# A change to a kernel

A Trainium2 kernel in raw Bass. Each change is traced through the code before it is run; then its result is given, and at the end why.

## The inputs

From the reference program:

~~~python
kernel_name = 'mk_gnn_resnorm_d1_gnn_r32_1f46d2'
_drawn_inputs = setup_inputs
def setup_inputs(seed: int=0):
    np.random.seed(seed)
    _w = jnp.asarray
    def _rec_inputs():
        import jax
        import jax.numpy as jnp
        _gk = jax.random.key(seed)
        x = -0.0003713 + 1 * jax.random.normal(jax.random.fold_in(_gk, 1), (50000, 128), jnp.float32)
        _s = jax.random.randint(jax.random.fold_in(_gk, 2), (25000,), 0, 50000, jnp.int32)
        _d = jax.random.randint(jax.random.fold_in(_gk, 3), (25000,), 0, 50000, jnp.int32)
        _loop = jnp.arange(50000, dtype=jnp.int32)
        src = jnp.concatenate([_s, _d, _loop])
        dst = jnp.concatenate([_d, _s, _loop])
        _o = jnp.argsort(dst, stable=True)
        src = src[_o]
        dst = dst[_o]
        return (x, src, dst)
    x, src, dst = _rec_inputs()
    def _L0_gnn_setup():
        import jax, jax.numpy as jnp
        import numpy as np
        NUM_NODES = 3125
        NUM_EDGES = 50000
        IN_DIM = 128
        OUT_DIM = 128
        key = jax.random.key(seed)
        k_x, k_e, k_ws, k_bs, k_wn, k_bn = jax.random.split(key, 6)
        bound = 1.0 / np.sqrt(IN_DIM)
        return {'x': jax.random.normal(k_x, (NUM_NODES, IN_DIM), dtype=jnp.float32), 'W_self': jax.random.uniform(k_ws, (OUT_DIM, IN_DIM), jnp.float32, -bound, bound), 'b_self': jax.random.uniform(k_bs, (OUT_DIM,), jnp.float32, -bound, bound), 'W_neigh': jax.random.uniform(k_wn, (OUT_DIM, IN_DIM), jnp.float32, -bound, bound), 'b_neigh': jax.random.uniform(k_bn, (OUT_DIM,), jnp.float32, -bound, bound), 'edge_index': jax.random.randint(k_e, (2, NUM_EDGES), 0, NUM_NODES, dtype=jnp.int64)}
    _L0_gnn_all = _L0_gnn_setup()
    _L0_gnn_in = {k: v for k, v in _L0_gnn_all.items() if k in ('W_self', 'b_self', 'W_neigh', 'b_neigh')}
    del _L0_gnn_all
    return {'x': x, 'src': src, 'dst': dst, 'L0_gnn_W_self': _L0_gnn_in['W_self'], 'L0_gnn_b_self': _L0_gnn_in['b_self'], 'L0_gnn_W_neigh': _L0_gnn_in['W_neigh'], 'L0_gnn_b_neigh': _L0_gnn_in['b_neigh']}
def setup_inputs(seed=0):
    import zlib
    import numpy as np
    out = dict(_drawn_inputs(seed))
    spreads = {}
    factors = {}
    for name, (base, spread) in spreads.items():
        noise = np.random.default_rng([zlib.crc32(name.encode()), seed]).standard_normal(out[name].shape)
        drawn = base * np.exp(spread * noise) if base else spread * noise
        out[name] = jnp.asarray(drawn.astype(out[name].dtype))
    for name, factor in factors.items():
        out[name] = (out[name] * factor).astype(out[name].dtype)
    return out
~~~

## The kernel

This version passes the check below. Parts that the changes do not touch are left out, as marked.

~~~python
import numpy as np
import concourse.bass as bass
from concourse import mybir
from contextlib import ExitStack
FP32 = mybir.dt.float32
BF16 = mybir.dt.bfloat16
INT32 = mybir.dt.int32
ALU = mybir.AluOpType
ACT = mybir.ActivationFunctionType
AXIS_X = mybir.AxisListType.X
P = 128
NODES, DIM, EDGES = 50000, 128, 100000
EPS = 1e-5
EDGE_ROWS = 125
EDGE_COLS = EDGES // EDGE_ROWS
BLOCK = 200
BLOCKS = EDGES // BLOCK
BLOCKS_PER_ROW = EDGE_COLS // BLOCK
# ... lines 19 to 22 left out
COLUMNS = 4
SPREAD = 99
ENTRIES = SPREAD * COLUMNS
WINDOW = 312
SHIFT_BITS = 8
# ... lines 28 to 33 stand in the diff
DEEP = 4
# ... lines 35 to 38 left out
PICK_AT = (0, 192, 472)
PICK = 800
LONGEST = WINDOW - P
LAP = 4096
# ... lines 43 to 48 left out
RING = 84
GATHER_SEMS = 8
SUM_BANKS = 3
LOAD = 4
GEN_EDGES = 125
# ... lines 54 to 60 left out
        def sb(name, shape, dtype=FP32):
            return ctx.enter_context(nc.sbuf_tensor(name, shape, dtype))
        def sem(name):
            return ctx.enter_context(nc.semaphore(name))
# ... lines 65 to 81 left out
def build_constants(nc, sb, sem, w_self, b_self, w_neigh, b_neigh):
    k = Constants()
# ... lines 84 to 90 stand in the diff
    k.wn = sb("wn", [P, DIM])
    k.wsum = sb("wsum", [P, DIM])
# ... lines 93 to 96 left out
    k.bs_row = sb("bs_row", [1, DIM])
    k.bn_row = sb("bn_row", [1, DIM])
    k.bias_row = sb("bias_row", [1, 2, DIM])
    k.bias_rest = sb("bias_rest", [1, 2, 2, DIM])
    k.bias_part = sb("bias_part", [1, 3, 2, DIM], BF16)
    k.bias = sb("bias", [BIAS_ROWS, TRIO, DIM], BF16)
    k.row0 = sb("row0", [P, P])
    k.is_row0 = sb("is_row0", [P, 1])
# ... lines 105 to 108 left out
def return_sems(k, sem):
    k.iotas = sem("iotas")
    k.weights_landed = sem("weights_landed")
    k.bn_landed = sem("bn_landed")
    k.consts_made = sem("consts_made")
    k.weights_turned = sem("weights_turned")
    k.weights_copied = sem("weights_copied")
    k.parts_made = sem("parts_made")
    k.parts_landed = sem("parts_landed")
def build_common_case(nc, ctx, k, x, src, dst, out):
    def sb(name, shape, dtype=FP32):
        return ctx.enter_context(nc.sbuf_tensor(name, shape, dtype))
    def sem(name):
        return ctx.enter_context(nc.semaphore(name))
# ... lines 123 to 160 stand in the diff
    chunk_dst = sb("chunk_dst", [P, ENTRIES])
    first_node = sb("first_node", [P, ENTRIES])
    local = sb("local", [P, ENTRIES])
# ... lines 164 to 170 stand in the diff
    expected = sb("expected", [1, TRIOS])
# ... lines 172 to 186 left out
    minus_mean = [sb(f"minus_mean{i}", [P, TRIO]) for i in range(DEEP)]
# ... lines 188 to 211 stand in the diff
    firsts_spread = sem("firsts_spread")
# ... lines 213 to 250 left out
    cleared_at = {lap_read_by(lap): lap for lap in range(LAPS - 1)}
# ... lines 252 to 270 stand in the diff
                sp.dma_start(x_in[tau % DEEP][0:tiles_of(tau)[1], 0:tiles_of(tau)[0], :], rows_of(x, tau)).then_inc(x_landed[tau % DEEP], 16)
# ... lines 272 to 277 left out
            def store_degrees(part, j0, j1):
                sp.wait_ge(degrees_done, part)
                for j in range(j0, j1):
                    sp.dma_start(degrees_dram[j * SPREAD * PARTS:(j + 1) * SPREAD * PARTS, :].rearrange("(p a) n -> p a n", a=PARTS),
                                 degrees[:, j, :].unsqueeze(1).to_broadcast([SPREAD, PARTS, P])).then_inc(degrees_stored, 16)
                sp.wait_ge(degrees_stored, 16 * j1)
            def store(tau):
                tiles, rows = tiles_of(tau)
                sp.wait_ge(result_done, tau + 1)
# ... lines 287 to 300 stand in the diff
                sp.dma_start(k.bias[TRIO * PARTS:BIAS_ROWS, q, :], k.bias_part[:, :, 1, :]).then_inc(k.parts_landed, 16)
# ... lines 302 to 314 left out
            for i in range(DEEP):
# ... lines 316 to 361 stand in the diff
                    pool.wait_ge(gathered[tau % GATHER_SEMS], gathers_upto(tau - GATHER_SEMS))
                if c >= RING:
                    pool.wait_ge(triples_summed, (c - RING) // TRIO + 2)
                nc.gpsimd.indirect_dma_start(ring[:, c % RING, :], None, x,
                                             bass.IndirectOffsetOnAxis(ap=chunk_src[:, c:c + 1], axis=0)
# ... lines 367 to 377 left out
        def _(dve):
            chain = [0]
            def link(ins):
                chain[0] += 1
# ... lines 382 to 509 stand in the diff
                dve.wait_ge(firsts_spread, part)
                link(v.tensor_copy(first_node[:, c0:c1], list_bank[:, 0:c1 - c0]))
                v.tensor_copy(offset_all[:, t0:t1], first_node[0:1, c0:c1:TRIO])
                v.tensor_tensor(carry[:, carry0:carry1], chunk_dst[:, carry0 * TRIO + TRIO - 1:carry1 * TRIO:TRIO],
                                first_node[:, (carry0 + 1) * TRIO:carry1 * TRIO + 1:TRIO], ALU.is_equal)
                link(v.tensor_tensor(local[:, c0:c1].rearrange("p (t q) -> p t q", q=TRIO),
                                     chunk_dst[:, c0:c1].rearrange("p (t q) -> p t q", q=TRIO),
                                     first_node[:, c0:c1:TRIO].unsqueeze(2).to_broadcast([P, t1 - t0, TRIO]), ALU.subtract))
# ... lines 518 to 527 stand in the diff
                dve.wait_ge(fields_turned, part)
                v.tensor_copy(chunk_src[:, c0:c1], list_bank[:, 0:c1 - c0]).then_inc(chunks_known, 1)
                v.tensor_copy(chunk_dst[:, c0:c1], list_bank[:, c1 - c0:2 * (c1 - c0)]).then_inc(chunks_known, 1)
# ... lines 531 to 536 stand in the diff
                firsts = first_node[0:1, 0:TRIOS * TRIO + 1]
                starts = firsts[:, 0:TRIOS * TRIO:TRIO]
                link(v.tensor_tensor(gap[:], firsts[:, 1:CHUNKS + 1], firsts[:, 0:CHUNKS], ALU.subtract))
                count(0, gap[:], LONGEST, ALU.is_gt)
                link(v.tensor_tensor(gap[:, 0:TRIOS - 1], firsts[:, 1:(TRIOS - 1) * TRIO:TRIO], starts[:, 0:TRIOS - 1], ALU.subtract))
                count(1, gap[:, 0:TRIOS - 1], SPANS[1][0], ALU.is_lt)
# ... lines 543 to 556 left out
                v.reduce_sum(checks[0:SPREAD, 3:4], kept_in_tile[:], AXIS_X).then_inc(checks_done, 1)
# ... lines 558 to 563 left out
            def build_picks(tau):
                if tau >= DEEP:
                    dve.wait_ge(triples_summed, tau - DEEP + 1)
                for c in chunks_of(tau):
                    q = c % TRIO
                    lo, hi = SPANS[q]
                    ins = v.tensor_scalar(pick[tau % DEEP][:, PICK_AT[q]:PICK_AT[q] + hi - lo], columns[:, lo:hi],
                                          local[:, c:c + 1], None, ALU.is_equal)
                ins.then_inc(pick_built, 1)
            def residual(tau):
# ... lines 574 to 578 left out
                v.scalar_tensor_tensor(y[tau % DEEP][0:rows, 0:tiles, :],
                                       h_bank[b][0:rows, 0:tiles * DIM].rearrange("p (q d) -> p q d", q=tiles), 0.0,
                                       x_in[tau % DEEP][0:rows, 0:tiles, :], ALU.max, ALU.add).then_inc(y_done, 1)
# ... lines 582 to 588 left out
            def statistics(tau):
# ... lines 590 to 592 left out
                for q in range(tiles):
                    ins = v.bn_stats(stats[b][0:rows, q, :], y[b][0:rows, q, :])
                ins.then_inc(stats_done, 1)
            def aggregate(tau):
# ... lines 597 to 599 left out
                for q in range(tiles):
                    ins = v.bn_aggr(mean_var[b][0:rows, q, :], stats[b][0:rows, q, :])
                ins.then_inc(mean_var_done, 1)
# ... lines 603 to 607 left out
            def scale_mean(tau):
# ... lines 609 to 611 left out
                v.scalar_tensor_tensor(minus_mean[b][0:rows, 0:tiles], mean_var[b][0:rows, 0:tiles, 0], -1.0,
                                       rstd[b][0:rows, 0:tiles], ALU.mult, ALU.mult).then_inc(norm_ready, 1)
            def later_lists(t):
# ... lines 615 to 629 left out
                    degrees_end(1, 2)
# ... lines 631 to 639 stand in the diff
                    degrees_start(2, COLUMNS)
# ... lines 641 to 654 stand in the diff
# ... lines 655 to 658 left out
            degrees_bits(0, 1, range(6, SHIFT_BITS))
# ... lines 660 to 681 left out
# ... lines 682 to 691 stand in the diff
            def turn_x(tau):
# ... lines 693 to 697 left out
                for q in range(tiles):
                    ins = nc.tensor.transpose(xt_bank[b][:, q * P:q * P + rows], x_in[tau % DEEP][0:rows, q, :], k.identity[0:rows, 0:rows])
                ins.then_inc(xt_turned, 1)
            def sum_chunks(tau):
# ... lines 702 to 709 left out
                for c in chunks:
                    q = c % TRIO
                    lo, hi = SPANS[q]
                    ins = mm(sums[:, lo:hi], ring[:, c % RING, :], pick[tau % DEEP][:, PICK_AT[q]:PICK_AT[q] + hi - lo],
                             start=(tau == 0 and q == 0), stop=(c == chunks[-1]), skip_group_check=True)
                ins.then_inc(triples_summed, 1)
            def products(tau):
# ... lines 717 to 726 left out
                for q in range(tiles):
                    h = h_bank[b][0:rows, q * DIM:q * DIM + DIM]
                    at = (tau * TRIO + q) * P % LAP
                    mm(h, x_t[b][:, q, 0:rows], k.wsum_t[:], start=False, stop=False)
                    ins = mm(h, sums_t[:, at:at + rows], k.wn_t[:], start=False, stop=(q == tiles - 1))
                ins.then_inc(h_done, 1)
            def turn_lists(part, j0, j1):
                pe.wait_ge(fields_done, part)
                for a in range(2):
                    for j in range(j0, j1):
                        at = (a * (j1 - j0) + j - j0) * SPREAD
                        ins = nc.tensor.transpose(list_bank[:, at:at + SPREAD], pair_value[:, a, j, :], k.identity[0:SPREAD, 0:SPREAD])
                ins.then_inc(fields_turned, 1)
            def spread_firsts(part, j0, j1):
                pe.wait_ge(chunks_known, 2 * part)
                mm(list_bank[:, 0:(j1 - j0) * SPREAD], k.row0[:], chunk_dst[:, j0 * SPREAD:j1 * SPREAD],
                   start=True, stop=True).then_inc(firsts_spread, 1)
            def later_lists(t):
                if t == 11:
                    turn_lists(2, 1, 2)
                if t == 13:
                    spread_firsts(2, 1, 2)
                if t == 39:
                    turn_lists(3, 2, COLUMNS)
                if t == 41:
                    spread_firsts(3, 2, COLUMNS)
            pe.wait_ge(k.weights_copied, 3)
            pe.wait_ge(k.parts_landed, 16 * 2 * TRIO)
            turn_lists(1, 0, 1)
            spread_firsts(1, 0, 1)
            turn_x(0)
            summed = 0
            for t in range(TRIOS):
# ... lines 760 to 767 left out
            mm(list_bank[0:1, 0:4], k.ones[:, 0:1], checks[:], start=True, stop=True).then_inc(checks_summed, 1)
        @block_.scalar
        def _(act):
            for i, w_t in enumerate((k.ws_t, k.wn_t, k.wsum_t)):
                act.wait_ge(k.weights_turned, i + 1)
                nc.scalar.copy(w_t[:], bank[3 + i][:, 0:P]).then_inc(k.weights_copied, 1)
# ... lines 774 to 780 left out
            def place_sums(tau):
                if tau % LOAD == 0:
                    load_offsets(tau)
                at = act.snap(held[tau % LOAD], min_val=0, max_val=LAP - 1)
# ... lines 785 to 797 left out
                nc.scalar.copy(sums_t[:, bass.ds(at, SPAN)], sum_bank[tau % SUM_BANKS][:, 0:SPAN]).then_inc(sums_placed, 1)
# ... lines 799 to 813 left out
            def normalise(tau):
# ... lines 815 to 819 left out
                for q in range(tiles):
                    ins = nc.scalar.activation(result[b][0:rows, q, :], y[b][0:rows, q, :], ACT.Identity,
                                               bias=minus_mean[b][0:rows, q:q + 1], scale=rstd[b][0:rows, q:q + 1])
                ins.then_inc(result_done, 1)
# ... lines 824 to 835 left out
def build_general_case(nc, ctx, k, x, src, dst, out):
    ROW = DIM + 4
    def sb(name, shape, dtype=FP32):
        return ctx.enter_context(nc.sbuf_tensor(name, shape, dtype))
    def sem(name):
        return ctx.enter_context(nc.semaphore(name))
# ... lines 842 to 905 left out
    with nc.Block() as block:
        @block.sync
        def _(sp):
            def program(sp):
                sp.dma_start(bs[:], k.inputs[1].rearrange("(a d) -> a d", a=1).partition_broadcast(P)).then_inc(bs_landed, 16)
# ... lines 911 to 914 left out
                with sp.Fori(0, GEN_STEPS, 1) as s:
                    edges = bass.ds(s * GEN_EDGES, GEN_EDGES)
                    sp.dma_start(dst_line[:], dst[edges].rearrange("(a e) -> a e", a=1).partition_broadcast(GEN_EDGES)).then_inc(step_landed, 16)
                    sp.dma_start(dst_own[:], dst[edges].rearrange("(e a) -> e a", a=1)).then_inc(step_landed, 16)
                    sp.dma_start(src_own[:], src[edges].rearrange("(e a) -> e a", a=1)).then_inc(step_landed, 16)
# ... lines 920 to 955 left out
                    def link(ins):
                        links[0] += 1
                        ins.then_inc(order, 1)
                        dve.wait_ge(order, s * EDGE_LINKS + links[0])
# ... lines 960 to 978 left out
                    def link(ins):
                        links[0] += 1
                        ins.then_inc(order, 1)
                        dve.wait_ge(order, n * TILE_LINKS + (GEN_STEPS * EDGE_LINKS + links[0]))
# ... lines 983 to 995 left out
        def _(pe):
            def program(pe):
                mm = nc.tensor.matmul
# ... lines 999 to 1038 left out
~~~

## The check

Each version is built for the chip and then run in the instruction-level simulator with its race detector on. The run must end, and the outputs must be finite and agree with the reference within bounds. A version can fail by a data race, a semaphore race, a deadlock, NaN or inf, wrong values, a read of memory that it has not written, or a refusal by the build. The simulator fills memory that was never written with NaN and refuses most reads of bytes that still belong to an earlier tile. The race detector takes semaphore waits and drains, with what follows from them, as order. Queue order serves between TensorE's matmuls and transposes, except in the row-tile case below; on another engine it does not order a compute instruction's write after an earlier compute instruction's read, whatever the distance. It also counts as data races, when nothing orders them, two engines on one PSUM bank and 32-partition quadrant, reads included; two matmuls from different row tiles of one tiling mode into one bank and quadrant; and two Pool instructions in which different Q7 cores both read or both write the same 16 partitions, the cores being counted from each operand's start partition. A wait on an engine's compute instruction covers its earlier compute instructions. Most reads of SBUF or PSUM bytes last written under another tensor's name are refused, padding included.

## Change 1, to the kernel above

~~~diff
--- before.py
+++ after.py
@@ -28,6 +28,7 @@
 HIGH_BITS = -(1 << 16)
 PAD = 400
 NO_NODE = 65535
+AT_ONCE = 2
 TRIO = 3
 TRIOS = -(-TILES // TRIO)
 FIRST_TRIOS = SPREAD // TRIO
@@ -84,7 +85,6 @@
     k.column = sb("column", [P, P])
     k.partition = sb("partition", [P, 1])
     k.identity = sb("identity", [P, P])
-    k.before = sb("before", [P, P])
     k.ones = sb("ones", [P, 1])
     k.eps = sb("eps", [P, 1])
     k.ws = sb("ws", [P, DIM])
@@ -123,38 +123,39 @@
     def scratch(name, shape, dtype):
         return nc.dram_tensor(name, shape, dtype, kind="Internal").ap()
     w_self, b_self, w_neigh, b_neigh = k.inputs
-    words_padded = scratch("words_padded", (EDGES + PAD, 1), INT32)
-    kept_upto_dram = scratch("kept_upto_dram", (BLOCKS, BLOCK), FP32)
-    ends_dram = scratch("ends_dram", (1, EDGE_ROWS * 2 * BLOCKS_PER_ROW), FP32)
+    src_padded = scratch("src_padded", (EDGES + PAD, 1), INT32)
+    dst_padded = scratch("dst_padded", (EDGES + PAD, 1), INT32)
     degrees_dram = scratch("degrees_dram", (ENTRIES * PARTS, P), BF16)
     edge_src = sb("edge_src", [EDGE_ROWS, EDGE_COLS], INT32)
     edge_dst = sb("edge_dst", [EDGE_ROWS, EDGE_COLS + 1], INT32)
     flag_a = sb("flag_a", [EDGE_ROWS, EDGE_COLS])
     flag_b = sb("flag_b", [EDGE_ROWS, EDGE_COLS])
-    kept_upto = sb("kept_upto", [EDGE_ROWS, EDGE_COLS])
-    dst_if_kept = sb("dst_if_kept", [EDGE_ROWS, EDGE_COLS], INT32)
-    edge_words = sb("edge_words", [EDGE_ROWS, EDGE_COLS], INT32)
-    pad_words = sb("pad_words", [1, PAD], INT32)
-    rows_before = sb("rows_before", [EDGE_ROWS, 1])
-    ends = sb("ends", [EDGE_ROWS, 2, BLOCKS_PER_ROW])
-    all_ends = sb("all_ends", [SPREAD, EDGE_ROWS, 2, BLOCKS_PER_ROW])
-    below = [sb(f"below{j}", [SPREAD, EDGE_ROWS * BLOCKS_PER_ROW]) for j in range(COLUMNS)]
+    pads = sb("pads", [1, 2, PAD], INT32)
+    end_dst = sb("end_dst", [1, BLOCKS], INT32)
+    end_at = sb("end_at", [1, BLOCKS])
+    ends = sb("ends", [1, 2, BLOCKS])
+    ones_row = sb("ones_row", [1, P])
+    below = [sb(f"below{j}", [SPREAD, BLOCKS]) for j in range(COLUMNS)]
+    dst_ahead = sb("dst_ahead", [SPREAD, COLUMNS, BLOCK])
+    rank_bound = sb("rank_bound", [SPREAD, COLUMNS])
     limit = sb("limit", [SPREAD, COLUMNS])
     counts = sb("counts", [SPREAD, 2, COLUMNS])
     block = sb("block", [SPREAD, 2, COLUMNS])
     block_index = sb("block_index", [SPREAD, 2, COLUMNS], INT32)
     in_block = sb("in_block", [SPREAD, 2, COLUMNS])
-    kept_block = sb("kept_block", [SPREAD, COLUMNS, BLOCK])
-    dst_block = sb("dst_block", [SPREAD, COLUMNS, BLOCK], INT32)
+    dst_block = sb("dst_block", [SPREAD, 2, COLUMNS, BLOCK], INT32)
     place = sb("place", [SPREAD, 2, COLUMNS])
     place_index = sb("place_index", [SPREAD, 2, COLUMNS], INT32)
     checks = sb("checks", [P, 4])
     check_sums = sb("check_sums", [1, 4])
     check_all = sb("check_all", [1, 1])
-    window = [sb(f"window{i}", [SPREAD, COLUMNS, WINDOW], INT32) for i in range(2)]
-    low = sb("low", [SPREAD, COLUMNS, WINDOW], INT32)
-    moves = sb("moves", [SPREAD, COLUMNS, WINDOW], INT32)
-    first_low = sb("first_low", [SPREAD, COLUMNS])
+    src_window = sb("src_window", [SPREAD, COLUMNS, WINDOW], INT32)
+    dst_window = sb("dst_window", [SPREAD, COLUMNS, WINDOW + 1], INT32)
+    tile_dst = sb("tile_dst", [SPREAD, COLUMNS, WINDOW + 1], INT32)
+    words = [sb(f"words{i}", [SPREAD, AT_ONCE, WINDOW], INT32) for i in range(2)]
+    flag = sb("flag", [SPREAD, AT_ONCE, WINDOW])
+    moves = sb("moves", [SPREAD, AT_ONCE, WINDOW], INT32)
+    first_dst = sb("first_dst", [SPREAD, COLUMNS])
     pair_field = sb("pair_field", [SPREAD, 2, COLUMNS, P], INT32)
     pair_value = sb("pair_value", [SPREAD, 2, COLUMNS, P])
     chunk_src = sb("chunk_src", [P, ENTRIES], INT32)
@@ -164,7 +165,6 @@
     carry = sb("carry", [P, TRIOS])
     offset_all = sb("offset_all", [1, ENTRIES // TRIO], INT32)
     offsets = sb("offsets", [1, ENTRIES // TRIO + LOAD], INT32)
-    tile_window = [sb(f"tile_window{i}", [SPREAD, COLUMNS, WINDOW], INT32) for i in range(2)]
     raw_at = sb("raw_at", [SPREAD, WINDOW])
     kept_in_tile = sb("kept_in_tile", [SPREAD, COLUMNS])
     degrees = sb("degrees", [SPREAD, COLUMNS, P], BF16)
@@ -188,24 +188,20 @@
     result = [sb(f"result{i}", [P, TRIO, DIM]) for i in range(DEEP)]
     bank = [ctx.enter_context(nc.psum_tensor(f"bank{i}", [P, 512], FP32)) for i in range(8)]
     sum_bank, xt_bank, h_bank, list_bank = bank[0:3], bank[3:5], bank[5:7], bank[7]
+    ends_bank = bank[0:2]
     edges_landed = sem("edges_landed")
     next_landed = sem("next_landed")
     next_set = sem("next_set")
     pads_set = sem("pads_set")
     padded_stored = sem("padded_stored")
-    row_counts = sem("row_counts")
-    rows_summed = sem("rows_summed")
-    upto_done = sem("upto_done")
-    upto_stored = sem("upto_stored")
-    ends_done = sem("ends_done")
-    ends_stored = sem("ends_stored")
     ends_landed = sem("ends_landed")
+    ends_known = sem("ends_known")
+    ends_spread = sem("ends_spread")
     blocks_found = sem("blocks_found")
     block_landed = [sem(f"block_landed{i}") for i in range(2 * COLUMNS)]
     places_found = sem("places_found")
     window_landed = [sem(f"window_landed{i}") for i in range(COLUMNS)]
     tile_window_landed = [sem(f"tile_window_landed{i}") for i in range(COLUMNS)]
-    words_done = sem("words_done")
     fields_done = sem("fields_done")
     fields_turned = sem("fields_turned")
     chunks_known = sem("chunks_known")
@@ -252,19 +248,19 @@
     with nc.Block() as block_:
         @block_.sync
         def _(sp):
-            sp.dma_start(edge_src[:], src.rearrange("(p e) -> p e", p=EDGE_ROWS)).then_inc(edges_landed, 16)
-            sp.dma_start(edge_dst[:, 0:EDGE_COLS], dst.rearrange("(p e) -> p e", p=EDGE_ROWS)).then_inc(edges_landed, 16)
-            sp.wait_ge(next_set, 1)
-            sp.dma_start(edge_dst[0:EDGE_ROWS - 1, EDGE_COLS:EDGE_COLS + 1],
-                         dst.rearrange("(p e) -> p e", p=EDGE_ROWS)[1:EDGE_ROWS, 0:1],
-                         allow_slow_non_contiguous=True).then_inc(next_landed, 16)
+            sp.dma_start(end_dst[:], dst.rearrange("(b e) -> b e", e=BLOCK)[:, BLOCK - 1:BLOCK].rearrange("b o -> o b"),
+                         allow_slow_non_contiguous=True).then_inc(ends_landed, 16)
+            for padded, edges in ((dst_padded, dst), (src_padded, src)):
+                sp.dma_start(padded[0:EDGES, :].rearrange("(p e) o -> p (e o)", p=EDGE_ROWS),
+                             edges.rearrange("(p e) -> p e", p=EDGE_ROWS)).then_inc(padded_stored, 16)
+            sp.wait_ge(pads_set, 2)
+            for a, padded in enumerate((src_padded, dst_padded)):
+                sp.dma_start(padded[EDGES:EDGES + PAD, :].rearrange("e o -> o e"), pads[:, a, :]).then_inc(padded_stored, 16)
             sp.dma_start(k.ws[:], w_self).then_inc(k.weights_landed, 16)
             sp.dma_start(k.wn[:], w_neigh).then_inc(k.weights_landed, 16)
             sp.dma_start(k.bs_row[:], b_self.rearrange("(a d) -> a d", a=1)).then_inc(k.weights_landed, 16)
             sp.dma_start(k.bn_row[:], b_neigh.rearrange("(a d) -> a d", a=1)).then_inc(k.weights_landed, 16)
             sp.dma_start(k.bn[:], b_neigh.rearrange("(a d) -> a d", a=1).partition_broadcast(P)).then_inc(k.bn_landed, 16)
-            sp.wait_ge(pads_set, 1)
-            sp.dma_start(words_padded[EDGES:EDGES + PAD, :].rearrange("e o -> o e"), pad_words[:]).then_inc(padded_stored, 16)
             def load_x(tau):
                 if tau >= DEEP:
                     sp.wait_ge(y_done, tau - DEEP + 1)
@@ -287,14 +283,12 @@
                 sp.dma_start(rows_of(out, tau), result[tau % DEEP][0:rows, 0:tiles, :]).then_inc(stored[tau % DEEP], 16)
             for tau in range(DEEP):
                 load_x(tau)
-            sp.wait_ge(ends_done, 1)
-            sp.dma_start(ends_dram[0, :].rearrange("(p w) -> p w", p=EDGE_ROWS), ends[:].rearrange("p a b -> p (a b)")).then_inc(ends_stored, 16)
-            sp.wait_ge(upto_done, 1)
-            sp.dma_start(kept_upto_dram.rearrange("(p b) e -> p (b e)", p=EDGE_ROWS), kept_upto[:]).then_inc(upto_stored, 16)
-            sp.wait_ge(ends_stored, 16)
-            sp.dma_start(all_ends[:].rearrange("p a b c -> p (a b c)"), ends_dram.partition_broadcast(SPREAD)).then_inc(ends_landed, 16)
-            sp.wait_ge(words_done, 1)
-            sp.dma_start(words_padded[0:EDGES, :].rearrange("(p e) o -> p (e o)", p=EDGE_ROWS), edge_words[:]).then_inc(padded_stored, 16)
+            sp.dma_start(edge_src[:], src.rearrange("(p e) -> p e", p=EDGE_ROWS)).then_inc(edges_landed, 16)
+            sp.dma_start(edge_dst[:, 0:EDGE_COLS], dst.rearrange("(p e) -> p e", p=EDGE_ROWS)).then_inc(edges_landed, 16)
+            sp.wait_ge(next_set, 1)
+            sp.dma_start(edge_dst[0:EDGE_ROWS - 1, EDGE_COLS:EDGE_COLS + 1],
+                         dst.rearrange("(p e) -> p e", p=EDGE_ROWS)[1:EDGE_ROWS, 0:1],
+                         allow_slow_non_contiguous=True).then_inc(next_landed, 16)
             sp.wait_ge(k.parts_made, 3)
             for q in range(TRIO):
                 sp.dma_start(k.bias[q * PARTS:(q + 1) * PARTS, q, :], k.bias_part[:, :, 0, :]).then_inc(k.parts_landed, 16)
@@ -316,46 +310,46 @@
                 sp.wait_ge(stored[i], 16 * len(range(i, TRIOS, DEEP)))
         @block_.gpsimd
         def _(pool):
-            def iota(out_, pattern, multiplier):
-                return nc.gpsimd.iota(out_, pattern, base=0, channel_multiplier=multiplier, allow_small_or_imprecise_dtypes=True)
+            def iota(out_, pattern, multiplier, base=0):
+                return nc.gpsimd.iota(out_, pattern, base=base, channel_multiplier=multiplier, allow_small_or_imprecise_dtypes=True)
+            iota(end_at[:], [[BLOCK, BLOCKS]], 0, BLOCK - 1).then_inc(k.iotas, 1)
+            iota(limit[:], [[P * SPREAD, COLUMNS]], P).then_inc(k.iotas, 1)
             iota(k.column[:], [[1, P]], 0).then_inc(k.iotas, 1)
             iota(k.partition[:], [[1, 1]], 1).then_inc(k.iotas, 1)
-            iota(limit[:], [[P * SPREAD, COLUMNS]], P).then_inc(k.iotas, 1)
+            iota(raw_at[:], [[1, WINDOW]], 0).then_inc(k.iotas, 1)
             iota(columns[:], [[1, SPAN]], 0).then_inc(k.iotas, 1)
-            iota(raw_at[:], [[1, WINDOW]], 0).then_inc(k.iotas, 1)
             iota(expected[:], [[TRIO * P, TRIOS]], 0).then_inc(k.iotas, 1)
             nc.gpsimd.memset(sums_t[:, 0:MARGIN], 0.0).then_inc(sums_cleared, 1)
             nc.gpsimd.memset(sums_t[:, LAP:LAP + MARGIN], 0.0).then_inc(sums_cleared, 1)
-            pool.wait_ge(upto_stored, 16)
-            def load_kept_blocks(js):
+            def load_blocks(a, js):
                 for j in js:
-                    nc.gpsimd.indirect_dma_start(kept_block[:, j, :], None, kept_upto_dram,
-                                                 bass.IndirectOffsetOnAxis(ap=block_index[:, 0, j:j + 1], axis=0)
-                                                 ).then_inc(block_landed[j], 16)
+                    nc.gpsimd.indirect_dma_start(dst_block[:, a, j, :], None, dst.rearrange("(b e) -> b e", e=BLOCK),
+                                                 bass.IndirectOffsetOnAxis(ap=block_index[:, a, j:j + 1], axis=0)
+                                                 ).then_inc(block_landed[a * COLUMNS + j], 16)
             def load_windows(js):
                 for j in js:
-                    nc.gpsimd.indirect_dma_start(window[0][:, j, :], None, words_padded,
-                                                 bass.IndirectOffsetOnAxis(ap=place_index[:, 0, j:j + 1], axis=0)
-                                                 ).then_inc(window_landed[j], 16)
+                    for mine, padded in ((dst_window, dst_padded), (src_window, src_padded)):
+                        nc.gpsimd.indirect_dma_start(mine[:, j, :], None, padded,
+                                                     bass.IndirectOffsetOnAxis(ap=place_index[:, 0, j:j + 1], axis=0)
+                                                     ).then_inc(window_landed[j], 16)
+            def load_tile_windows(js):
+                for j in js:
+                    nc.gpsimd.indirect_dma_start(tile_dst[:, j, :], None, dst_padded,
+                                                 bass.IndirectOffsetOnAxis(ap=place_index[:, 1, j:j + 1], axis=0)
+                                                 ).then_inc(tile_window_landed[j], 16)
             pool.wait_ge(blocks_found, 1)
-            load_kept_blocks([0])
-            pool.wait_ge(blocks_found, 2)
-            load_kept_blocks(range(1, COLUMNS))
-            pool.wait_ge(padded_stored, 32)
+            load_blocks(0, [0])
+            pool.wait_ge(padded_stored, 64)
             pool.wait_ge(places_found, 1)
             load_windows([0])
+            pool.wait_ge(blocks_found, 2)
+            load_blocks(0, range(1, COLUMNS))
             pool.wait_ge(blocks_found, 3)
-            for j in range(COLUMNS):
-                nc.gpsimd.indirect_dma_start(dst_block[:, j, :], None, dst.rearrange("(b e) -> b e", e=BLOCK),
-                                             bass.IndirectOffsetOnAxis(ap=block_index[:, 1, j:j + 1], axis=0)
-                                             ).then_inc(block_landed[COLUMNS + j], 16)
+            load_blocks(1, range(COLUMNS))
             pool.wait_ge(places_found, 2)
+            load_tile_windows(range(COLUMNS))
+            pool.wait_ge(places_found, 3)
             load_windows(range(1, COLUMNS))
-            pool.wait_ge(places_found, 3)
-            for j in range(COLUMNS):
-                nc.gpsimd.indirect_dma_start(tile_window[0][:, j, :], None, words_padded,
-                                             bass.IndirectOffsetOnAxis(ap=place_index[:, 1, j:j + 1], axis=0)
-                                             ).then_inc(tile_window_landed[j], 16)
             def gather(c):
                 tau = c // TRIO
                 if c % TRIO == 0 and tau >= GATHER_SEMS:
@@ -382,128 +376,116 @@
                 ins.then_inc(dve_order, 1)
                 dve.wait_ge(dve_order, chain[0])
             v = nc.vector
+            v.memset(pads[:, 0, :], 0).then_inc(pads_set, 1)
+            v.memset(pads[:, 1, :], NODES).then_inc(pads_set, 1)
             v.memset(edge_dst[:, EDGE_COLS:EDGE_COLS + 1], NO_NODE).then_inc(next_set, 1)
-            v.memset(pad_words[:], NODES + 1).then_inc(pads_set, 1)
+            v.memset(ones_row[:], 1.0)
+            dve.wait_ge(k.iotas, 4)
+            v.tensor_scalar(k.identity[:], k.column[:], k.partition[:, 0:1], None, ALU.is_equal).then_inc(k.consts_made, 1)
+            link(v.tensor_scalar(k.is_row0[:], k.partition[:], 0.0, None, ALU.is_equal))
+            v.tensor_scalar(k.row0[:], k.column[:], 0.0, k.is_row0[:, 0:1], ALU.mult, ALU.add)
+            dve.wait_ge(ends_landed, 16)
+            v.tensor_tensor(ends[:, 0, :], end_at[:], end_dst[:], ALU.subtract).then_inc(ends_known, 1)
+            v.tensor_copy(ends[:, 1, :], end_dst[:]).then_inc(ends_known, 1)
             v.memset(k.ones[:], 1.0)
             v.memset(k.eps[:], EPS)
             v.memset(checks[:], 0.0)
             for i in range(DEEP):
                 v.memset(degrees_t[i][:], 1.0)
             link(v.memset(k.bias[:], 0.0))
-            dve.wait_ge(k.iotas, 2)
-            v.tensor_scalar(k.before[:], k.column[:], k.partition[:, 0:1], None, ALU.is_gt)
-            v.tensor_scalar(k.identity[:], k.column[:], k.partition[:, 0:1], None, ALU.is_equal).then_inc(k.consts_made, 1)
-            link(v.tensor_scalar(k.is_row0[:], k.partition[:], 0.0, None, ALU.is_equal))
-            link(v.tensor_scalar(k.row0[:], k.column[:], 0.0, k.is_row0[:, 0:1], ALU.mult, ALU.add))
-            dve.wait_ge(edges_landed, 32)
-            v.tensor_tensor(flag_a[:], edge_src[:], edge_dst[:, 0:EDGE_COLS], ALU.not_equal)
-            dve.wait_ge(next_landed, 16)
-            link(v.tensor_tensor(flag_b[:], edge_dst[:, 1:EDGE_COLS + 1], edge_dst[:, 0:EDGE_COLS], ALU.is_equal))
-            link(v.tensor_tensor(flag_b[:], flag_a[:], flag_b[:], ALU.max))
-            v.tensor_tensor_scan(kept_upto[:], flag_b[:], flag_b[:], 0.0, ALU.add, ALU.max).then_inc(row_counts, 1)
-            dve.wait_ge(rows_summed, 1)
-            link(v.tensor_copy(rows_before[:], list_bank[0:EDGE_ROWS, 0:1]))
-            link(v.tensor_copy(checks[0:EDGE_ROWS, 2:3], kept_upto[:, EDGE_COLS - 1:EDGE_COLS]))
-            v.tensor_scalar(kept_upto[:], kept_upto[:], rows_before[:, 0:1], None, ALU.add).then_inc(upto_done, 1)
-            dve.wait_ge(upto_done, 1)
-            v.tensor_copy(ends[:, 0, :], kept_upto[:, BLOCK - 1:EDGE_COLS:BLOCK])
-            v.tensor_copy(ends[:, 1, :], edge_dst[:, BLOCK - 1:EDGE_COLS:BLOCK]).then_inc(ends_done, 1)
-            link(v.scalar_tensor_tensor(dst_if_kept[:], edge_dst[:, 0:EDGE_COLS], 1.0, flag_b[:], ALU.add, ALU.mult))
-            v.scalar_tensor_tensor(edge_words[:], edge_src[:], 16, dst_if_kept[:], ALU.logical_shift_left, ALU.bitwise_or).then_inc(words_done, 1)
-            dve.wait_ge(k.weights_landed, 64)
-            v.tensor_tensor(k.wsum[:], k.ws[:], k.wn[:], ALU.add).then_inc(k.consts_made, 1)
-            v.tensor_copy(k.bias_row[:, 0, :], k.bn_row[:])
-            link(v.tensor_tensor(k.bias_row[:, 1, :], k.bs_row[:], k.bn_row[:], ALU.add))
-            v.tensor_copy(k.bias_part[:, 0, :, :], k.bias_row[:]).then_inc(k.parts_made, 1)
-            dve.wait_ge(k.parts_made, 1)
-            link(v.tensor_tensor(k.bias_rest[:, 0, :, :], k.bias_row[:], k.bias_part[:, 0, :, :], ALU.subtract))
-            v.tensor_copy(k.bias_part[:, 1, :, :], k.bias_rest[:, 0, :, :]).then_inc(k.parts_made, 1)
-            dve.wait_ge(k.parts_made, 2)
-            link(v.tensor_tensor(k.bias_rest[:, 1, :, :], k.bias_rest[:, 0, :, :], k.bias_part[:, 1, :, :], ALU.subtract))
-            v.tensor_copy(k.bias_part[:, 2, :, :], k.bias_rest[:, 1, :, :]).then_inc(k.parts_made, 1)
-            link(v.tensor_tensor(flag_a[:], edge_dst[:, 1:EDGE_COLS + 1], edge_dst[:, 0:EDGE_COLS], ALU.is_lt))
-            v.reduce_sum(checks[0:EDGE_ROWS, 0:1], flag_a[:], AXIS_X)
-            dve.wait_ge(ends_landed, 16)
-            dve.wait_ge(k.iotas, 6)
             def find_blocks(a, j0, j1):
                 for j in range(j0, j1):
-                    ins = v.tensor_scalar(below[j][:].rearrange("p (a b) -> p a b", a=EDGE_ROWS), all_ends[:, :, a, :],
+                    ins = v.tensor_scalar(below[j][:], ends_bank[a][0:SPREAD, 0:BLOCKS],
                                           limit[:, j:j + 1], 0.0, (ALU.is_le, ALU.is_lt)[a], ALU.add, accum_out=counts[:, a, j:j + 1])
                 link(ins)
                 link(v.tensor_scalar(block[:, a, j0:j1], counts[:, a, j0:j1], float(BLOCKS - 1), None, ALU.min))
                 v.tensor_copy(block_index[:, a, j0:j1], block[:, a, j0:j1]).then_inc(blocks_found, 1)
-            def find_places(a, j0, j1):
+            def find_rank_places(j0, j1):
                 for j in range(j0, j1):
-                    dve.wait_ge(block_landed[a * COLUMNS + j], 16)
-                    ins = v.tensor_scalar(below[j][:, 0:BLOCK], (kept_block, dst_block)[a][:, j, :], limit[:, j:j + 1], 0.0,
-                                          (ALU.is_le, ALU.is_lt)[a], ALU.add, accum_out=in_block[:, a, j:j + 1])
+                    dve.wait_ge(block_landed[j], 16)
+                v.tensor_tensor(dst_ahead[:, j0:j1, :], dst_block[:, 0, j0:j1, :],
+                                raw_at[:, 0:BLOCK].unsqueeze(1).to_broadcast([SPREAD, j1 - j0, BLOCK]), ALU.subtract)
+                link(v.scalar_tensor_tensor(rank_bound[:, j0:j1], block[:, 0, j0:j1], float(BLOCK), limit[:, j0:j1], ALU.mult, ALU.subtract))
+                for j in range(j0, j1):
+                    ins = v.tensor_scalar(below[j][:, 0:BLOCK], dst_ahead[:, j, :], rank_bound[:, j:j + 1], 0.0,
+                                          ALU.is_ge, ALU.add, accum_out=in_block[:, 0, j:j + 1])
                 link(ins)
-                link(v.scalar_tensor_tensor(place[:, a, j0:j1], block[:, a, j0:j1], float(BLOCK), in_block[:, a, j0:j1], ALU.mult, ALU.add))
-                v.tensor_copy(place_index[:, a, j0:j1], place[:, a, j0:j1]).then_inc(places_found, 1)
+                link(v.scalar_tensor_tensor(place[:, 0, j0:j1], block[:, 0, j0:j1], float(BLOCK), in_block[:, 0, j0:j1], ALU.mult, ALU.add))
+                v.tensor_scalar(place_index[:, 0, j0:j1], place[:, 0, j0:j1], -1.0, None, ALU.add).then_inc(places_found, 1)
+            def find_tile_places(j0, j1):
+                for j in range(j0, j1):
+                    dve.wait_ge(block_landed[COLUMNS + j], 16)
+                    ins = v.tensor_scalar(below[j][:, 0:BLOCK], dst_block[:, 1, j, :], limit[:, j:j + 1], 0.0,
+                                          ALU.is_lt, ALU.add, accum_out=in_block[:, 1, j:j + 1])
+                link(ins)
+                link(v.scalar_tensor_tensor(place[:, 1, j0:j1], block[:, 1, j0:j1], float(BLOCK), in_block[:, 1, j0:j1], ALU.mult, ALU.add))
+                v.tensor_copy(place_index[:, 1, j0:j1], place[:, 1, j0:j1]).then_inc(places_found, 1)
+            dve.wait_ge(k.iotas, 7)
+            dve.wait_ge(ends_spread, 1)
             find_blocks(0, 0, 1)
             find_blocks(0, 1, COLUMNS)
-            find_places(0, 0, 1)
+            find_rank_places(0, 1)
+            dve.wait_ge(ends_spread, 2)
             find_blocks(1, 0, COLUMNS)
-            find_places(0, 1, COLUMNS)
             def pack_start(j0, j1):
-                js = slice(j0, j1)
+                js, at = slice(j0, j1), slice(0, j1 - j0)
                 for j in range(j0, j1):
-                    dve.wait_ge(window_landed[j], 16)
-                link(v.tensor_scalar(low[:, js, :], window[0][:, js, :], 0xFFFF, None, ALU.bitwise_and))
-                link(v.tensor_copy(first_low[:, js], low[:, js, 0]))
+                    dve.wait_ge(window_landed[j], 32)
+                v.tensor_tensor(flag[:, at, :], dst_window[:, js, 1:WINDOW + 1], dst_window[:, js, 0:WINDOW], ALU.is_equal)
+                link(v.tensor_copy(first_dst[:, js], dst_window[:, js, 0]))
                 for j in range(j0, j1):
-                    ins = v.tensor_scalar(moves[:, j, :], low[:, j, :], first_low[:, j:j + 1], 0.0, ALU.subtract, ALU.max)
+                    ins = v.scalar_tensor_tensor(moves[:, j - j0, :], dst_window[:, j, 0:WINDOW], first_dst[:, j:j + 1], flag[:, j - j0, :],
+                                                 ALU.subtract, ALU.mult)
                 link(ins)
-                link(v.scalar_tensor_tensor(window[1][:, js, :], window[0][:, js, :], HIGH_BITS, moves[:, js, :],
-                                            ALU.bitwise_and, ALU.bitwise_or))
-            def shift_select(two, js, bit):
+                link(v.scalar_tensor_tensor(words[1][:, at, :], src_window[:, js, :], 16, moves[:, at, :],
+                                            ALU.logical_shift_left, ALU.bitwise_or))
+            def shift_select(j0, j1, bit):
+                js = slice(0, j1 - j0)
                 step = 1 << bit
                 old, new = 1 - bit % 2, bit % 2
                 put = min(WINDOW, P + (1 << SHIFT_BITS) - 2 * step)
                 read = min(WINDOW, put + step)
-                link(v.tensor_scalar(moves[:, js, 0:read], two[old][:, js, 0:read], 31 - bit, 31,
+                link(v.tensor_scalar(moves[:, js, 0:read], words[old][:, js, 0:read], 31 - bit, 31,
                                      ALU.logical_shift_left, ALU.arith_shift_right))
-                link(v.scalar_tensor_tensor(two[new][:, js, 0:put], moves[:, js, 0:put], -1, two[old][:, js, 0:put],
+                link(v.scalar_tensor_tensor(words[new][:, js, 0:put], moves[:, js, 0:put], -1, words[old][:, js, 0:put],
                                             ALU.bitwise_xor, ALU.bitwise_and))
-            def shift_move(two, js, bit):
+            def shift_move(j0, j1, bit):
+                js = slice(0, j1 - j0)
                 step = 1 << bit
                 old, new = 1 - bit % 2, bit % 2
                 put = min(WINDOW, P + (1 << SHIFT_BITS) - 2 * step)
                 read = min(WINDOW, put + step)
-                link(v.copy_predicated(two[new][:, js, 0:read - step], moves[:, js, step:read], two[old][:, js, step:read]))
+                link(v.copy_predicated(words[new][:, js, 0:read - step], moves[:, js, step:read], words[old][:, js, step:read]))
             def pack_bits(j0, j1, bits):
                 for bit in bits:
-                    shift_select(window, slice(j0, j1), bit)
-                    shift_move(window, slice(j0, j1), bit)
+                    shift_select(j0, j1, bit)
+                    shift_move(j0, j1, bit)
             def pack_end(j0, j1):
-                js = slice(j0, j1)
-                final = window[1 - SHIFT_BITS % 2]
-                v.tensor_scalar(pair_field[:, 0, js, :], final[:, js, 0:P], 16, None, ALU.logical_shift_right)
-                link(v.tensor_scalar(pair_field[:, 1, js, :], final[:, js, 0:P], 0xFFFF, None, ALU.bitwise_and))
+                js, at = slice(j0, j1), slice(0, j1 - j0)
+                final = words[1 - SHIFT_BITS % 2]
+                v.tensor_scalar(pair_field[:, 0, js, :], final[:, at, 0:P], 16, None, ALU.logical_shift_right)
+                link(v.tensor_scalar(pair_field[:, 1, js, :], final[:, at, 0:P], 0xFFFF, None, ALU.bitwise_and))
                 for j in range(j0, j1):
-                    v.tensor_scalar(pair_value[:, 1, j, :], pair_field[:, 1, j, :], first_low[:, j:j + 1], -1.0, ALU.add, ALU.add)
+                    v.tensor_scalar(pair_value[:, 1, j, :], pair_field[:, 1, j, :], first_dst[:, j:j + 1], None, ALU.add)
                 v.tensor_copy(pair_value[:, 0, js, :], pair_field[:, 0, js, :]).then_inc(fields_done, 1)
             def degrees_start(j0, j1):
-                js = slice(j0, j1)
+                js, at = slice(j0, j1), slice(0, j1 - j0)
                 for j in range(j0, j1):
                     dve.wait_ge(tile_window_landed[j], 16)
-                v.tensor_scalar(low[:, js, :], tile_window[0][:, js, :], 0xFFFF, None, ALU.bitwise_and)
-                link(v.tensor_scalar(moves[:, js, :], tile_window[0][:, js, :], 16, None, ALU.logical_shift_right))
-                v.tensor_scalar(low[:, js, :], low[:, js, :], 0.0, None, ALU.is_equal)
+                v.tensor_tensor(flag[:, at, :], tile_dst[:, js, 1:WINDOW + 1], tile_dst[:, js, 0:WINDOW], ALU.not_equal)
                 for j in range(j0, j1):
-                    ins = v.scalar_tensor_tensor(tile_window[0][:, j, :], moves[:, j, :], limit[:, j:j + 1], raw_at[:], ALU.subtract, ALU.subtract)
+                    ins = v.scalar_tensor_tensor(moves[:, j - j0, :], tile_dst[:, j, 0:WINDOW], limit[:, j:j + 1], raw_at[:], ALU.subtract, ALU.subtract)
                 link(ins)
-                link(v.scalar_tensor_tensor(tile_window[1][:, js, :], tile_window[0][:, js, :], -1.0, low[:, js, :], ALU.mult, ALU.mult))
+                link(v.scalar_tensor_tensor(words[1][:, at, :], moves[:, at, :], -1.0, flag[:, at, :], ALU.mult, ALU.mult))
             def degrees_bits(j0, j1, bits):
-                for bit in bits:
-                    shift_select(tile_window, slice(j0, j1), bit)
-                    shift_move(tile_window, slice(j0, j1), bit)
+                pack_bits(j0, j1, bits)
             def degrees_end(j0, j1):
                 js = slice(j0, j1)
-                final = tile_window[1 - SHIFT_BITS % 2]
-                v.reduce_max(kept_in_tile[:, js], final[:, js, 0:P], AXIS_X)
-                v.tensor_copy(degrees[:, js, 0:1], final[:, js, 0:1])
-                link(v.tensor_tensor(degrees[:, js, 1:P], final[:, js, 1:P], final[:, js, 0:P - 1], ALU.subtract))
+                at = slice(0, j1 - j0)
+                final = words[1 - SHIFT_BITS % 2]
+                v.reduce_max(kept_in_tile[:, js], final[:, at, 0:P], AXIS_X)
+                v.tensor_copy(degrees[:, js, 0:1], final[:, at, 0:1])
+                link(v.tensor_tensor(degrees[:, js, 1:P], final[:, at, 1:P], final[:, at, 0:P - 1], ALU.subtract))
                 dve.sem_inc(degrees_done, 1)
             def spread_lists(part, t0, t1, carry0, carry1):
                 c0, c1 = t0 * TRIO, t1 * TRIO
@@ -518,10 +500,17 @@
                 link(v.scalar_tensor_tensor(local[:, carry0 * TRIO + TRIO - 1:carry1 * TRIO:TRIO], carry[:, carry0:carry1], float(LAP),
                                             local[:, carry0 * TRIO + TRIO - 1:carry1 * TRIO:TRIO], ALU.mult, ALU.add))
                 v.tensor_scalar(offsets[:, t0:t1], offset_all[:, t0:t1], LAP - 1, None, ALU.bitwise_and).then_inc(offsets_known, 1)
+            dve.wait_ge(k.weights_landed, 64)
+            v.tensor_tensor(k.wsum[:], k.ws[:], k.wn[:], ALU.add).then_inc(k.consts_made, 1)
+            v.tensor_copy(k.bias_row[:, 0, :], k.bn_row[:])
+            link(v.tensor_tensor(k.bias_row[:, 1, :], k.bs_row[:], k.bn_row[:], ALU.add))
+            v.tensor_copy(k.bias_part[:, 0, :, :], k.bias_row[:]).then_inc(k.parts_made, 1)
             pack_start(0, 1)
-            pack_bits(0, 1, range(0, 4))
-            find_places(1, 0, COLUMNS)
-            pack_bits(0, 1, range(4, SHIFT_BITS))
+            pack_bits(0, 1, range(0, 3))
+            find_tile_places(0, COLUMNS)
+            pack_bits(0, 1, range(3, 5))
+            find_rank_places(1, COLUMNS)
+            pack_bits(0, 1, range(5, SHIFT_BITS))
             pack_end(0, 1)
             def take_lists(part, j0, j1):
                 c0, c1 = j0 * SPREAD, j1 * SPREAD
@@ -531,6 +520,21 @@
                 dve.wait_ge(chunks_known, 2 * part)
             take_lists(1, 0, 1)
             spread_lists(1, 0, FIRST_TRIOS, 0, FIRST_TRIOS - 1)
+            dve.wait_ge(k.parts_made, 1)
+            link(v.tensor_tensor(k.bias_rest[:, 0, :, :], k.bias_row[:], k.bias_part[:, 0, :, :], ALU.subtract))
+            v.tensor_copy(k.bias_part[:, 1, :, :], k.bias_rest[:, 0, :, :]).then_inc(k.parts_made, 1)
+            dve.wait_ge(k.parts_made, 2)
+            link(v.tensor_tensor(k.bias_rest[:, 1, :, :], k.bias_rest[:, 0, :, :], k.bias_part[:, 1, :, :], ALU.subtract))
+            v.tensor_copy(k.bias_part[:, 2, :, :], k.bias_rest[:, 1, :, :]).then_inc(k.parts_made, 1)
+            def check_edges():
+                dve.wait_ge(edges_landed, 32)
+                dve.wait_ge(next_landed, 16)
+                v.tensor_tensor(flag_a[:], edge_src[:], edge_dst[:, 0:EDGE_COLS], ALU.is_equal)
+                link(v.tensor_tensor(flag_b[:], edge_dst[:, 1:EDGE_COLS + 1], edge_dst[:, 0:EDGE_COLS], ALU.not_equal))
+                link(v.tensor_tensor(flag_b[:], flag_a[:], flag_b[:], ALU.mult))
+                v.reduce_sum(checks[0:EDGE_ROWS, 2:3], flag_b[:], AXIS_X)
+                link(v.tensor_tensor(flag_a[:], edge_dst[:, 1:EDGE_COLS + 1], edge_dst[:, 0:EDGE_COLS], ALU.is_lt))
+                link(v.reduce_sum(checks[0:EDGE_ROWS, 0:1], flag_a[:], AXIS_X))
             def check():
                 def count(column, values, bound, how):
                     link(v.tensor_scalar(unused[:, 0:values.shape[1]], values, float(bound), 0.0, how, ALU.add, accum_out=faults[:, column:column + 1]))
@@ -631,9 +635,9 @@
                 if t == 20:
                     pack_start(2, COLUMNS)
                 if 21 <= t < 37 and t % 2:
-                    shift_select(window, slice(2, COLUMNS), (t - 21) // 2)
+                    shift_select(2, COLUMNS, (t - 21) // 2)
                 if 21 <= t < 37 and t % 2 == 0:
-                    shift_move(window, slice(2, COLUMNS), (t - 21) // 2)
+                    shift_move(2, COLUMNS, (t - 21) // 2)
                 if t == 37:
                     pack_end(2, COLUMNS)
                 if t == 38:
@@ -641,14 +645,16 @@
                 if t == 39:
                     take_lists(3, 2, COLUMNS)
                 if 39 <= t < 55 and t % 2:
-                    shift_select(tile_window, slice(2, COLUMNS), (t - 39) // 2)
+                    shift_select(2, COLUMNS, (t - 39) // 2)
                 if 39 <= t < 55 and t % 2 == 0:
-                    shift_move(tile_window, slice(2, COLUMNS), (t - 39) // 2)
+                    shift_move(2, COLUMNS, (t - 39) // 2)
                 if t == 41:
                     spread_lists(3, 2 * FIRST_TRIOS, ENTRIES // TRIO, 2 * FIRST_TRIOS - 1, TRIOS - 1)
                 if t == 55:
                     degrees_end(2, COLUMNS)
                 if t == 60:
+                    check_edges()
+                if t == 65:
                     check()
             build_picks(0)
             degrees_start(0, 1)
@@ -682,10 +688,9 @@
         @block_.tensor
         def _(pe):
             mm = nc.tensor.matmul
-            pe.wait_ge(k.consts_made, 1)
-            pe.wait_ge(row_counts, 1)
-            mm(list_bank[0:EDGE_ROWS, 0:1], k.before[0:EDGE_ROWS, 0:EDGE_ROWS], kept_upto[:, EDGE_COLS - 1:EDGE_COLS],
-               start=True, stop=True).then_inc(rows_summed, 1)
+            for a in range(2):
+                pe.wait_ge(ends_known, a + 1)
+                mm(ends_bank[a][0:SPREAD, 0:BLOCKS], ones_row[0:1, 0:SPREAD], ends[:, a, :], start=True, stop=True).then_inc(ends_spread, 1)
             pe.wait_ge(k.consts_made, 2)
             for i, w in enumerate((k.ws, k.wn, k.wsum)):
                 nc.tensor.transpose(bank[3 + i][:, 0:P], w[:], k.identity[:]).then_inc(k.weights_turned, 1)
~~~

### Trace

1. Hunks in order.
- Constants: `AT_ONCE = 2` added; `k.before` dropped.
- Allocations: `src_padded`/`dst_padded` in DRAM; `pads`, `end_dst`, `end_at`, `ends [1,2,500]`, `ones_row`, `dst_ahead`, `rank_bound`, a wider `dst_block`, `src_window`, `dst_window`, `tile_dst`, `words`, `flag`, smaller `moves`; `kept_upto`, `all_ends`, `window`, `low`, `tile_window` removed.
- PSUM and semaphores: `ends_bank = bank[0:2]`; `ends_known`, `ends_spread` added; row, upto, ends-stored and words semaphores removed.
- SP: `end_dst` load, DRAM-to-DRAM copies, pads; edge loads moved behind `load_x`.
- Pool: seven iotas, reordered gathers.
- DVE: new search, pack and degree code; `parts_made` work split in two; `check_edges`.
- Later lists: new call forms, `check_edges` at t = 60.
- PE: two broadcast matmuls replace the row-count matmul.

2. SBUF space. Removed bytes per partition are about 52.1 KB (20 KB of it `window` and `tile_window`); added are about 46.3 KB. The total shrinks, so this closes.

3. Start-up counts. Pool increments `k.iotas` for `end_at`, `limit`, `column`, `partition`, `raw_at`, `columns`, `expected`: seven. DVE waits 4 before `identity` (column and partition are third and fourth) and 7 before `find_blocks`. `pads_set` gets 2 and SP waits 2. `padded_stored` gets two copies plus two pad stores, 64, and Pool waits 64. Closed by `pool.wait_ge(padded_stored, 64)`, a full total as the Trainium skill's page "DMA: Bandwidth & Descriptors" asks.

4. The broadcast matmuls. `ones_row` is written by a memset with no increment; is it ready for PE? `ends_known` comes from later DVE instructions, and a wait covers earlier ones on the engine. Output `ends_bank[a][0:99, 0:500]` is 2000 bytes, inside one 2 KiB bank, the limit in the skill's "PSUM — Partial Sum Buffer". DVE reads bank 0 after `ends_spread` 1 while PE may write bank 1: different banks. `sum_chunks` reuses bank 0 only after PE's `pe.wait_ge(fields_done, part)`, and `fields_done` 1 follows both `find_blocks` calls. Closed there.

5. Rank search. With one self loop last in each node's group, g(i) = i − dst[i] never falls, and the kept edge of rank r is the last index with g ≤ r. Block count uses `end_at − end_dst <= limit`. In the block, dst − e ≥ block·200 − limit is the same test, and the place is count − 1. For limit 0 that gives the last index with g ≤ 0, a kept edge. For limit 50048 all 500 ends count, the clamp gives 499, in-block is 200, place is 99999. That edge is the dropped loop of node 49999; the pads behind it have dst 50000, move 1, and land over it. The field becomes 1 + 49999 = 50000. The read ends at 99999 + 313 = 100312, below 100400. No wrong value here.

6. Packing. `flag` is "next dst equal", using element 312 of `dst_window`; `moves` is (dst − first)·flag, the number of dropped edges since the window start. `words[1]` gets src << 16 | moves. The final buffer is `words[1 - 8 % 2]` = `words[1]`. For (2, 4) the slice is 0:2, which fits `AT_ONCE`. `dst_ahead` is unlinked but the following `link` on `rank_bound` covers it. `flag` in `pack_start` is covered by the link on `first_dst`.

7. Sharing `words` between packing and degrees. Part 3 packs at t = 20 to 37 and does degrees at 38 to 55, so it does not interleave; `pack_end`'s second link covers its reads of `final`. The part 2 schedule is in left-out lines and is not judged.

8. Gather handshakes. Pool: `blocks_found` 1, `places_found` 1, `blocks_found` 2, 3, `places_found` 2, 3. DVE produces blocks 1, blocks 2, then place 1 from block 0, then blocks 3, then `find_tile_places` as place 2, then `find_rank_places(1, COLUMNS)` as place 3. `pack_start(0, 1)` waits `window_landed[0]` at 32, two gathers. No cycle appears between Pool and DVE: Pool issues the tile blocks on `blocks_found` 3, before it waits for place 2.

9. The split bias work. Before the change DVE raised `k.parts_made` to 3 ahead of the block search. Now only the first increment stays ahead: `v.tensor_copy(k.bias_part[:, 0, :, :], k.bias_row[:]).then_inc(k.parts_made, 1)`, before `pack_start(0, 1)`. Increments two and three stand after `take_lists(1, 0, 1)` and `spread_lists(1, 0, FIRST_TRIOS, 0, FIRST_TRIOS - 1)`. Does anything that `take_lists` needs depend on them?
- DVE in `take_lists(1, ...)`: `dve.wait_ge(fields_turned, part)`, value 1.
- `fields_turned` is incremented only at the end of PE's `turn_lists`; the first call is `turn_lists(1, 0, 1)`.
- PE ahead of that call: `pe.wait_ge(k.weights_copied, 3)`, then `pe.wait_ge(k.parts_landed, 16 * 2 * TRIO)`, value 96.
- `k.parts_landed` comes from SP's six bias DMAs, which stand after `sp.wait_ge(k.parts_made, 3)`.
- `k.parts_made` is 1 until DVE passes `take_lists`.

10. Could the 96 be reached otherwise? Six DMAs of 16 are exactly 96, all in the SP loop behind the wait for 3. The last hunk ends at the weight transposes and leaves PE's `parts_landed` wait in front of `turn_lists(1, 0, 1)`. DVE executes in order, so `bias_part[:, 1]` and `[:, 2]` cannot be made early. The cycle DVE → PE → SP → DVE has no exit and does not depend on timing.

11. Other new waits, briefly. SP's early `pads_set` and `next_set` are met by the first DVE memsets. `ends_landed` is met by SP's first DMA. PE's `weights_copied` is met through `consts_made` 2, raised before `pack_start`. `row0` lost its link, but PE reads it after `chunks_known` 2, a later DVE increment. So execution reaches the cycle without an earlier visible fault.

12. Forecast. Arithmetic, space, banks and gather order hold on the printed lines. The certain fault is the ring: DVE waits for `fields_turned` 1, PE for `parts_landed` 96, SP for `parts_made` 3, with `parts_made` stuck at 1. The run should stop as a deadlock during start-up, after `pack_end(0, 1)`.

Verdict before the run: it deadlocks (chance of passing: 2 in 100).

### Result

The version deadlocked.

~~~text
DeadlockException: Deadlock detected!
simulate(): machine quiescent with 8 timeline(s) still parked — deadlock:
  Core 0: SP waits for DVE, DVE waits for PE, PE waits for SP.
  The program has branches, so an instruction said to be still to come may never run.
  Core 0: SP is stuck at I-72 (DMACopy, kernel.py:294): parts_made (Sem106) is 1 and must be >= 3. DVE I-2714 (TensorCopy, kernel.py:525) would add 1, but comes 10 instructions after I-2698, where DVE is stuck; 1 more instruction would add to it.
  Core 0: DVE is stuck at I-2698 (TensorCopy, kernel.py:518): fields_turned (Sem135) is 0 and must be >= 1. PE I-5669 (Matmult, kernel.py:743) would add 1, but comes 2 instructions after I-5667, where PE is stuck; 2 more instructions would add to it.
  Core 0: PE is stuck at I-5667 (EventSemaphore, just before kernel.py:743): parts_landed (Sem107) is 0 and must be >= 96. SP I-72 (DMACopy, kernel.py:294) would add 16, but SP is stuck at it; 5 more instructions would add to it.
  Core 0: PL is stuck at I-946 (RegisterMove, just before kernel.py:359): chunks_known (Sem136) is 0 and must be >= 1. DVE I-2698 (TensorCopy, kernel.py:518) would add 1, but DVE is stuck at it; 5 more instructions would add to it.
  Core 0: ACT is stuck at I-8704 (TensorCopy, kernel.py:810): xt_turned (Sem167) is 0 and must be >= 1. PE I-5675 (Matmult, kernel.py:704) would add 1, but comes 6 instructions after I-5667, where PE is stuck; 130 more instructions would add to it.
~~~

## Trying a fix

Steps 9 and 10 found this ring: SP needs `parts_made` 3 and has 1, DVE needs `fields_turned` 1, PE needs `parts_landed` 96 and has 0. Moving only PE's bias wait behind `spread_firsts(1, 0, 1)` opens it and keeps the deferred bias work.

~~~diff
--- before.py
+++ after.py
@@ -757,7 +757,7 @@
                     spread_firsts(3, 2, COLUMNS)
             pe.wait_ge(k.weights_copied, 3)
-            pe.wait_ge(k.parts_landed, 16 * 2 * TRIO)
             turn_lists(1, 0, 1)
             spread_firsts(1, 0, 1)
+            pe.wait_ge(k.parts_landed, 16 * 2 * TRIO)
             turn_x(0)
             summed = 0
~~~

PE can now raise `fields_turned` and `firsts_spread` without the bias; DVE then reaches `parts_made` 3, SP stores six parts, and PE receives 96 before `turn_x(0)`. Neither moved call reads `k.bias`, and no count or space changes. The remaining risk is a fault the early stop hid: left-out part 2 scheduling of `words`, or stale written-bits in bank 1 from `ends_bank`. The left-out code likely handles both, so a pass is expected. Chance of passing: 85 in 100.

The patched version passed the check.

The pass confirms the ring: `turn_lists(1, 0, 1)` now raises `fields_turned` before PE waits for 96. The patch cures it, keeps the deferred bias work and adds no order; `turn_x(0)` still waits for the bias. The forecast's remarks on `words` and bank 1 guessed at left-out lines. Its "six parts" is wrong: `k.bias_part` holds three parts, and SP issues six DMAs, each of which carries all three for one of the two bias rows. Raising `k.parts_made` to 3 ahead of `take_lists(1, 0, 1)` would also serve, giving up the deferral past `take_lists` and `spread_lists`. The patched version was not run on a chip.

## Why change 1 failed

The deciding rule comes from the code: an engine parked at a wait does not reach the increments behind it.

In the original kernel PE had the same order, but DVE made all three bias parts before its block search, and so before any wait for `fields_turned`.

A chip would hang too (not run), since no timing opens the ring.

The trace in hindsight. Steps 9 and 10 decided it, and step 12's place, after `pack_end(0, 1)`, matches DVE's stop.

Step 4's "both `find_blocks` calls" fits only the two that read bank 0, (0, 0, 1) and (0, 1, COLUMNS); a third, (1, 0, COLUMNS), reads bank 1. All precede `fields_done` 1, so its conclusion stands. Step 7 is false in "`pack_end`'s second link": `pack_end` has one `link`, on its second instruction. It covers both reads of `final`, so that conclusion stands too. Step 9's "stays ahead" is false of the block search, which its sentence before names: the first increment now stands after all three `find_blocks` calls. It is still ahead of `pack_start(0, 1)` and `take_lists(1, 0, 1)`, so the ring is as the step found it.

The patched version keeps the new rank search, gather order and shared `words`, which settles those doubts for this check. Step 7 left part 2's schedule to unprinted lines.

To carry over. When increments are moved later on one engine, past a wait, follow each consumer of that semaphore through the other engines and check that no wait that depends on the moved increments, directly or through another engine, stands in its own engine's program order ahead of the increment that ends the wait they were moved past.
